# A change to a kernel

A Trainium2 kernel in raw Bass. Each change is traced through the code before it is run; then its result is given, and at the end why.

## The inputs

From the reference program:

~~~python
kernel_name = 'mk_seq_postln_d2_jaxref_r8_c25c16'
~~~

The reference program's inputs, by name, type and shape:

~~~text
L0_attn_x: float32 [8, 256, 128]
L0_attn_Wqkv: float32 [128, 384]
L0_attn_bqkv: float32 [384]
L0_attn_Wproj: float32 [128, 128]
L0_attn_bproj: float32 [128]
L0_ffn_W_exp: float32 [128, 512]
L0_ffn_b_exp: float32 [512]
L0_ffn_up_weights: float32 [9, 256, 2, 2]
L0_ffn_up_bias: float32 [512]
L0_ffn_down_weights: float32 [9, 256, 2, 2]
L0_ffn_W_con: float32 [512, 128]
L0_ffn_b_con: float32 [128]
L0_ffn_down_bias: float32 [128]
L1_attn_Wqa: float32 [128, 64]
L1_attn_Wqb: float32 [64, 128]
L1_attn_Wkva: float32 [128, 32]
L1_attn_Wkvb: float32 [32, 64]
L1_attn_Wout: float32 [128, 128]
L1_attn_bout: float32 [128]
L1_ffn_w_gate: int32 [384, 128]
L1_ffn_w_up: int32 [384, 128]
L1_ffn_w_down: int32 [128, 384]
~~~

## The kernel

This version passes the check below. Parts that the changes do not touch are left out, as marked.

~~~python
import numpy as np
import concourse.bass as bass
from concourse import mybir
from contextlib import ExitStack
NB = 8
T = 256
W = 128
P = 128
H = 16
D = W // H
TOK = NB * T
NT = TOK // P
QT = T // P
HU = 512
HC = HU // P
LOW = 7
HS = 384
SC = HS // P
DEQUANT = float(np.float32(1.0 / 127.0))
QLORA, KVLORA, KVH = 64, 32, 4
FT = 512
NF = TOK // FT
FS = FT // P
EPS = 1e-5
SCALE = float(D) ** -0.5
MASKED = -1e30
BATCHES = 2 * NB
HEADS = BATCHES * H
QUADS = HEADS // 4
STRIPS, GROUPS, STRIP = 4, 4, 32
PARTS, SPREADS = 2, 6
QK_RING, V_RING, E_RING, LN_RING, BANKS = 2, 3, 4, 3, 8
VCOL, VPAD, BLOCK = 32, 264, 32
FAC = 2 ** (LOW + 1) - 2
QUAD, LEAD = 4, 12
AT_MT, HURRY = (-4, 4), BATCHES - 2
AT_QK, AT_QK1, AT_ROPE, AT_HIGH, AT_LOW, AT_SPREAD, AT_CAST = (-44, -36), -48, -36, -32, -28, -24, (-16, -12)
AT_UP0, AT_GELU, AT_DN0, AT_LN0, AT_XT0 = (52, 52, 56, 56), 60, (64, 68), 72, 76
FFN1 = {b: ((40, 40, 48), 64, 68) for b in range(NB, BATCHES)}
FFN1.update({BATCHES - 4: ((40, 40, 52), 60, 68), BATCHES - 3: ((40, 44, 52), 60, 64),
             BATCHES - 2: ((36, 40, 40), 52, 56), BATCHES - 1: ((32, 32, 32), 40, 44)})
SHARED = range(NB, BATCHES - 4)
LATE_GATES = {(BATCHES - 3, 2): HEADS + 4, (BATCHES - 2, 0): HEADS + 8, (BATCHES - 2, 1): HEADS + 12, (BATCHES - 2, 2): HEADS + 12}
BXU, BXD, TURN, JOIN, BV, XB_AT, WF_AT, LATE = (4, 8), 16, 36, 36, 4, 16, 40, 0
AT_XB, AT_XB0 = 36, 88
FINAL = HEADS + 36
STEPS = range(0, FINAL, QUAD)
def batch_at(g, offset, layers=(0, 1)):
    b, rest = divmod(g - offset, H)
    return b if rest == 0 and 0 <= b < BATCHES and b // NB in layers else None
def attention_at(g, offset):
    for b in range(BATCHES):
        if g == H * b + offset + (QUAD if NB <= b < HURRY else 0):
            return b
    return None
def turned_at(g):
    for b in range(BATCHES):
        late = b % 2 == 0 if b < NB else b < BATCHES - 1
        if g == H * b + (AT_LN if b == BATCHES - 1 else AT_XT + QUAD if late else AT_XT):
            return b
    return None
def products_at(g):
    for b in range(BATCHES):
        first = 8 if b < NB and b % 2 == 0 else 12
        if g == H * b + first:
            return 2 * b
    b = attention_at(g, 16)
    return None if b is None else 2 * b + 1
AT_NORM, AT_PROJ, AT_LN, AT_XT = 20, 24, 28, 32
def projected_at(g):
    if g == 0:
        return 2
    for b in range(3, BATCHES):
        if g == H * b + (AT_QK[b % 2] if b < NB else AT_QK1):
            return b
    return None
def values_at(g):
    for b in range(1, BATCHES):
        if g == H * b - (4 if b <= NB else 8):
            return b
    return None
def ups_at(g):
    return [(b, c) for b in FFN1 for c in range(SC) if g == H * b + FFN1[b][0][c]]
def ffn1_at(g, i):
    for b in FFN1:
        if g == H * b + FFN1[b][i]:
            return b
    return None
def shared(i):
    return i // SC + NB in SHARED
def half_at(g, offsets):
    for t in range(2):
        if (b := batch_at(g, offsets[t])) is not None:
            return 2 * b + t
    return None
def order_of(m):
    return QUAD * (m // QUAD) + (m + 2) % QUAD + 1
def tile_at(g, offset):
    n, rest = divmod(g - offset, 2 * H)
    return n if rest == 0 and 0 <= n < NF else None
def block_kernel(nc, x_nat, x_t, wfirst, bfirst, wqk0, wv0, bqk0, bv0, wproj, bproj, u0, d0, fac_u, fac_d, bfw, bup, bcon, bdown,
                 wqa_t, wqb, wkva_t, wkvb, wout, bout, rope_c, rope_s, wi_all, const, causal, out):
    F32, F32R, I32 = mybir.dt.float32, mybir.dt.float32r, mybir.dt.int32
    ALU = mybir.AluOpType
    ACT = mybir.ActivationFunctionType
    AX = mybir.AxisListType
    ctx = ExitStack()
    with ctx:
        def sb(name, shape, dt=F32):
            return ctx.enter_context(nc.sbuf_tensor(name, shape, dt))
        def sem(name):
            return ctx.enter_context(nc.semaphore(name))
        wfirst_sb = sb("wfirst_sb", [P, GROUPS, 2, W])
        bfirst_sb = sb("bfirst_sb", [P, GROUPS, 2])
        wqk_sb = sb("wqk_sb", [P, 2, W])
        bqk_sb = sb("bqk_sb", [P, 2])
        wv_sb = sb("wv_sb", [P, W])
        bv_sb = sb("bv_sb", [P, 1])
        bv_all = sb("bv_all", [P, W])
        wproj_sb = sb("wproj_sb", [P, W])
        bproj_sb = sb("bproj_sb", [P, W])
        u_sb = sb("u_sb", [P, HC, W + 1])
        d_sb = sb("d_sb", [P, HC, W])
        up = [sb(f"up{i}", [P, HC, W + 1]) for i in range(2)]
        down = sb("down", [P, HC, W])
        own = sb("own", [P, HC, W + 1])
        other = sb("other", [P, HC, W + 1])
        room_a, room_c = sb("room_a", [P, 2 * GROUPS * T]), sb("room_c", [P, 4 * HC * FAC])
        def part(room, first, shape):
            size = int(np.prod(shape))
            names = "abcd"[:len(shape)]
            return room[:, first:first + size].rearrange(f"p ({' '.join(names)}) -> p {' '.join(names)}", **dict(zip(names, shape)))
        facs = [part(room_c, i * HC * FAC, [HC, FAC]) for i in range(2)]
        path = [part(room_c, (2 + i) * HC * FAC, [HC, FAC]) for i in range(2)]
        bfw_sb = sb("bfw_sb", [P, 2, 2, 2, HC])
        bup_sb = sb("bup_sb", [P, HC])
        bhid = sb("bhid", [P, HC])
        bcon_sb = sb("bcon_sb", [P, W])
        bdown_sb = sb("bdown_sb", [P, W])
        wup = sb("wup", [P, HU])
        wqa_sb = sb("wqa_sb", [QLORA, W])
        wqb_sb = sb("wqb_sb", [QLORA, W])
        wkva_sb = sb("wkva_sb", [KVLORA, W])
        wkvb_sb = sb("wkvb_sb", [KVLORA, 2 * W])
        wl1 = sb("wl1", [P, 3, W])
        wout_sb = sb("wout_sb", [P, W])
        bout_sb = sb("bout_sb", [P, W])
# ... lines 148 to 164 left out
        QK = sb("QK", [P, QK_RING, GROUPS, 2, T], F32R)
        V = sb("V", [P, V_RING, 4, VPAD])
# ... lines 167 to 171 left out
        E = sb("E", [P, E_RING, 4, 2 * T])
# ... lines 173 to 185 left out
        banks = [ctx.enter_context(nc.psum_tensor(f"bank{i}", [P, 512], F32)) for i in range(BANKS)]
# ... lines 187 to 191 left out
        idle_ready, first_ps, first_out, first_keys = sem("idle_ready"), sem("first_ps"), sem("first_out"), sem("first_keys")
        path_ready = [sem(f"path_ready{i}") for i in range(2)]
        mid_ready = sem("mid_ready")
        bx_ps, bx_out, bd_ps, bd_out = sem("bx_ps"), sem("bx_out"), sem("bd_ps"), sem("bd_out")
        up_ready, wup_ps, wup_ready, bhid_ready = sem("up_ready"), sem("wup_ps"), sem("wup_ready"), sem("bhid_ready")
        wl1_ps, wl1_ready, wf_ready = sem("wl1_ps"), sem("wl1_ready"), sem("wf_ready")
        pool_chain, dve_chain, act_chain = sem("pool_chain"), sem("dve_chain"), sem("act_chain")
        A = {n: sem(f"a_{n}") for n in (
            "qk_ps", "qk_out", "y_out", "rotated", "high_ready", "low_ready", "qk_ready", "v_ps", "v_ready", "sm_ps", "max_done", "mx_ready", "mt_ps", "mt_ready",
            "st_ps", "exp_done", "masked", "pv_ps", "turned", "rec_ready", "at_ready", "att_ready", "proj_ps",
            "res_done", "var_ready", "ln_ready", "xt_ps", "xt_ready", "xb_ready")}
        F0 = {n: sem(f"f0_{n}") for n in (
            "up_ps", "pre_ready", "hid_ready", "down_ps", "res_done", "var_ready", "ln_ready", "xt_ps", "xt_ready", "xb_ready")}
        F1 = {n: sem(f"f1_{n}") for n in (
            "up_ps", "th_ready", "gated", "product", "hid_ready", "down_ps", "res_done", "var_ready", "ln_ready")}
        spread_in = sem("spread_in")
        const_ready, mxp_clean = sem("const_ready"), sem("mxp_clean")
        swapped = [sem(f"swapped{i}") for i in range(2)]
        stored = [sem(f"stored{i}") for i in range(2)]
        def hidden_done(i):
            return (F1["product"], i + 1) if shared(i) else (F1["hid_ready"], i + 1 - SC * len(SHARED))
        def gate_done(i):
            return (F1["gated"], i + 1) if shared(i) else hidden_done(i)
        g_bank = {}
        block = ctx.enter_context(nc.Block())
        def over_partitions(vec):
            return vec.rearrange("(a n) -> a n", a=1).broadcast_to([P, W])
        def layer(b):
            return b // NB
        def place(m):
            b, h = divmod(m, H)
            return b, h // STRIPS, h % STRIPS
        @block.sync
        def _(sp):
            sp.dma_start(xt[:, 0:T], x_t[:, 0:T]).then_inc(ld["x0"], 16)
            sp.dma_start(wqk_sb[:, :, :], wqk0).then_inc(ld["qk"], 16)
            sp.dma_start(bqk_sb[:, :], bqk0).then_inc(ld["qk"], 16)
            sp.dma_start(xt[:, T:2 * T], x_t[:, T:2 * T]).then_inc(ld["x1"], 16)
            sp.dma_start(const_sb[:, :, :], const).then_inc(ld["id"], 16)
            sp.dma_start(xt[:, 2 * T:TOK], x_t[:, 2 * T:TOK]).then_inc(ld["x"], 16)
            sp.dma_start(wv_sb[:, :], wv0).then_inc(ld["v"], 16)
            loads = [(ld["up"], facs[0][:, :, :], fac_u), (ld["up"], u_sb[:, :, :], u0),
                     (ld["bv"], wproj_sb[:, :], wproj), (ld["bv"], bproj_sb[:, :], over_partitions(bproj)), (ld["bvc"], bv_sb[:, :], bv0)]
            for loaded, dst, src in loads:
                sp.dma_start(dst, src).then_inc(loaded, 16)
            late = [(ld["xb"], xb[:, :, :], x_nat)]
            late += [(ld["next"], dst[:, :], over_partitions(src))
                     for dst, src in ((bcon_sb, bcon), (bdown_sb, bdown), (bout_sb, bout))]
            late += [(ld["next"], wout_sb[:, :], wout)]
            late += [(ld["l1"], dst[:, :], src)
                     for dst, src in ((wqa_sb, wqa_t), (wqb_sb, wqb), (wkva_sb, wkva_t), (wkvb_sb, wkvb))]
            late += [(ld["rope"], ropec_sb[:, :, :], rope_c), (ld["rope"], ropes_sb[:, :, :], rope_s),
                     (ld["rope"], mask_sb[:, :], causal), (ld["gate"], wi[:, :, :], wi_all)]
            def spread(b):
                sp.wait_ge(A["low_ready"], b)
                if b > 1:
                    sp.wait_ge(A["qk_ready"], 2 * (b - 1))
                for t in range(PARTS):
                    sp.dma_start(spread_qk[3 * t:P:4, :, :, :], parts[:, b % 2, t, :, :]).then_inc(spread_in, 16)
                for t in range(PARTS):
                    for s in range(2):
                        sp.dma_start(spread_qk[1 + t:P:4, :, s, :], parts[:, b % 2, (s + t) % 2, s, :]).then_inc(spread_in, 16)
            spread(1)
            for loaded, dst, src in ((ld["bf"], bfw_sb[:, :, :, :, :], bfw), (ld["bf"], d_sb[:, :, :], d0),
                                     (ld["bf"], facs[1][:, :, :], fac_d), (ld["bf"], bup_sb[:, :], bup)):
                sp.dma_start(dst, src).then_inc(loaded, 16)
            for g in STEPS:
                if (b := batch_at(g, AT_SPREAD)) is not None and b >= 2:
                    spread(b)
                if (b := projected_at(g - QUAD)) is not None and layer(b) == 1:
                    sp.wait_ge(A["y_out"], b - NB + 1)
                    if b > NB:
                        sp.wait_ge(A["rotated"], b - NB)
                    for lo in range(0, P, STRIP // 2):
                        hi = lo ^ STRIP // 2
                        sp.dma_start(rs[lo:lo + STRIP // 2, :, :], ry[hi:hi + STRIP // 2, :, :]).then_inc(swapped[b % 2], 16)
                i = (g - LATE) // 2
                for loaded, dst, src in late[i:i + 2]:
                    sp.dma_start(dst, src).then_inc(loaded, 16)
                if (b := ffn1_at(g - QUAD, 2)) is not None:
                    i = b - NB
                    sp.wait_ge(F1["ln_ready"], i + 1)
                    done = N1["ln"][:, i % 2, :, :] if b < BATCHES - 1 else NL["ln"][:, 0, :, :]
                    sp.dma_start(out[:, i * QT:(i + 1) * QT, :], done).then_inc(stored[i % 2], 16)
            for i in range(2):
                sp.wait_ge(stored[i], 16 * NB // 2)
        @block.tensor
        def _(pe):
            last_reader = {}
            claimed = [0]
            def take(i, task, semaphore, value):
                if i in last_reader:
                    pe.wait_ge(*last_reader[i])
                last_reader[i] = (semaphore, value)
                g_bank[task] = banks[i]
                return banks[i]
            def claim(task, semaphore, value, g=0):
                i = claimed[0]
                claimed[0] += 1
                if g >= HEADS:
                    return take(i % BANKS, task, semaphore, value)
                assert i < QUAD
                if g + LEAD >= HEADS:
                    return take(QUAD + i, task, semaphore, value)
                if tile_at(g - QUAD, AT_GELU) is None:
                    i = ((0, 2, 3, 1) if g < NB * H else (2, 3, 0, 1))[i]
                return take(QUAD * (g // QUAD % 2) + i, task, semaphore, value)
            def max_scores(m, c):
                b, r, j = place(m)
                rows = slice(STRIP * j, STRIP * (j + 1))
                both = whole[rows, r, :, :] if b == 0 else QK[rows, b % QK_RING, r, :, :]
                if layer(b) == 0:
                    cols, keys = slice(c * T, (c + 1) * T), slice(0, T)
                else:
                    cols, keys = (slice(T, T + P), slice(0, P)) if c == 0 else (slice(0, T), slice(0, T))
                ins = nc.tensor.matmul(g_bank["max", m][:, cols], both[:, 0, c * P:(c + 1) * P], both[:, 1, keys], start=True, stop=True)
                if c == 0:
                    ins.then_inc(A["sm_ps"], 1)
            def exp_scores(m, c):
                b, r, j = place(m)
                rows = slice(STRIP * j, STRIP * (j + 1))
                both = whole[rows, r, :, :] if b == 0 else QK[rows, b % QK_RING, r, :, :]
                q0 = c * P if layer(b) == 1 else 0
                nc.tensor.matmul(g_bank["exp", m][:, c * T:(c + 1) * T - q0], both[:, 1, c * P:(c + 1) * P], both[:, 0, q0:T],
                                 start=(c == 0), stop=False)
            def less_maximum(m):
                b, r, j = place(m)
                rows = slice(STRIP * j, STRIP * (j + 1))
                ones, most = const_r[rows, 1 + r % 2, :], mt[rows, m // 8 % 2, :]
                if layer(b) == 0:
                    ins = nc.tensor.matmul(g_bank["exp", m][:, :].rearrange("p (c t) -> p c t", c=2), ones,
                                           most.unsqueeze(1).broadcast_to([STRIP, 2, T]), start=False, stop=True)
                else:
                    for c in range(2):
                        ins = nc.tensor.matmul(g_bank["exp", m][:, c * T:(c + 1) * T - c * P], ones, most[:, c * P:T],
                                               start=False, stop=(c == 1))
                ins.then_inc(A["st_ps"], 1)
            def banks_for_maxima(maxima, i):
                for m in maxima:
                    take(i % BANKS, ("max", m), A["max_done"], order_of(m))
                    i += 1
                for m in maxima:
                    b, r, j = place(m)
                    if b == 0 and m % QUAD == 2:
                        pe.wait_ge(first_out, 2 * r + 1)
                        if r == 0:
                            pe.wait_ge(first_keys, 1)
                    elif b and m % 8 == 2:
                        pe.wait_ge(A["qk_ready"], 2 * (b - 1) + m % H // 8 + 1)
            def banks_for_exps(exps, i):
                for m in exps:
                    take(i % BANKS, ("exp", m), A["exp_done"], m + 1)
                    i += 1
            def maxima_at_first(maxima, at):
                banks_for_maxima(maxima, at)
                for c in (1, 0):
                    for m in maxima:
                        max_scores(m, c)
            def first_exp_scores():
                banks_for_exps((0, 1), 2)
                for c in range(2):
                    for m in (0, 1):
                        exp_scores(m, c)
            def step_scores(g, at):
                ahead = range(g + LEAD, g + LEAD + QUAD)
                def come_off():
                    if g % 8 == 0:
                        pe.wait_ge(A["mt_ready"], g // 8 + 1)
                    for m in (g, g + 1):
                        less_maximum(m)
                if g == 0:
                    come_off()
                    banks_for_maxima(ahead[2:], at)
                    for c in (1, 0):
                        for m in ahead[2:]:
                            max_scores(m, c)
                else:
                    banks_for_maxima(ahead[2:], at)
                    banks_for_exps((g, g + 1), at + 2)
                    for long in range(2):
                        for m in ahead[2:]:
                            max_scores(m, 1 - long)
                        for m in (g, g + 1):
                            exp_scores(m, long)
                    come_off()
                banks_for_exps((g + 2, g + 3), at + QUAD + 2)
                for c in range(2):
                    for m in (g + 2, g + 3):
                        exp_scores(m, c)
                for m in (g + 2, g + 3):
                    less_maximum(m)
                banks_for_maxima(ahead[:2], at + QUAD)
                for c in (1, 0):
                    for m in ahead[:2]:
                        max_scores(m, c)
            def last_scores(g):
                banks_for_exps(range(g, g + QUAD), 0)
                if g % 8 == 0:
                    pe.wait_ge(A["mt_ready"], g // 8 + 1)
                for long in range(2):
                    for m in range(g, g + QUAD):
                        exp_scores(m, long)
                for m in range(g, g + QUAD):
                    less_maximum(m)
            def project_group(r, i):
                bank = take(i, ("first", r), first_out, 2 * r + 1)
                if r == 0:
                    keys = take(i + 1, "keys", first_keys, 1)
                    pe.wait_ge(ld["x0"], 16)
                    pe.wait_ge(ld["first"], 32)
                elif r == 1:
                    pe.wait_ge(ld["groups"], 16)
                for s in range(2):
                    to = keys if r == 0 and s == 1 else bank
                    ins = nc.tensor.matmul(to[:, s * T:(s + 1) * T], wfirst_sb[:, r, s, :], xt[:, 0:T], start=True, stop=True)
                ins.then_inc(first_ps, 1)
            def turn_maxima(n, bank):
                pe.wait_ge(A["mx_ready"], n + 1)
                if n == 0:
                    pe.wait_ge(const_ready, 1)
                for q in range(QT):
                    ins = nc.tensor.matmul(bank[:, q * P:(q + 1) * P], mxp[:, n % 2, q, :], const_r[:, 0, :], start=True, stop=True)
                ins.then_inc(A["mt_ps"], 1)
            def project(b, bank):
                if layer(b) == 0:
                    if b == 1:
                        pe.wait_ge(ld["x1"], 16)
# ... lines 419 to 421 left out
                elif b % 2 == 0:
                    pe.wait_ge(F0["xt_ready"], (b - NB) // 2 + 1)
                    if b == NB:
                        pe.wait_ge(wl1_ready, 1)
                w = wqk_sb if layer(b) == 0 else wl1
                for s in range(2):
                    ins = nc.tensor.matmul(bank[:, s * T:(s + 1) * T], w[:, s, :], xt[:, (b % NB) * T:(b % NB + 1) * T], start=True, stop=True)
                ins.then_inc(A["qk_ps"], 1)
            def project_values(b, bank):
                if b == 0:
                    pe.wait_ge(ld["v"], 16)
                x0 = (b % NB) * T
                for k in range(QT):
                    ins = nc.tensor.matmul(bank[:, k * P:(k + 1) * P], xt[:, x0 + k * P:x0 + (k + 1) * P],
                                           wv_sb[:, :] if layer(b) == 0 else wl1[:, 2, :], start=True, stop=True)
                ins.then_inc(A["v_ps"], 1)
            def turn_tokens(b, g):
                bank = claim(("xt", b), A["xt_ready"], b + 1, g)
                pe.wait_ge(A["ln_ready"], b + 1)
                for q in range(QT):
                    ins = nc.tensor.transpose(bank[:, q * P:(q + 1) * P], NA["ln"][:, b % LN_RING, q, :], id32[:, :])
                ins.then_inc(A["xt_ps"], 1)
            def project_out(b, g):
                bank = claim(("proj", b), A["res_done"], b + 1, g)
                pe.wait_ge(A["att_ready"], b + 1)
                if b == 0:
                    pe.wait_ge(ld["bv"], 32)
                elif b == NB:
                    pe.wait_ge(ld["next"], 64)
                for q in range(QT):
                    ins = nc.tensor.matmul(bank[:, q * P:(q + 1) * P], att[:, q * P:(q + 1) * P],
                                           (wproj_sb if layer(b) == 0 else wout_sb)[:, :], start=True, stop=True)
                ins.then_inc(A["proj_ps"], 1)
            pe.wait_ge(idle_ready, 1)
# ... lines 456 to 471 left out
            for g in STEPS:
# ... lines 473 to 478 left out
                if (b := projected_at(g)) is not None:
                    semaphore, value = (A["qk_out"], 2 * b) if layer(b) == 0 else (A["y_out"], b - NB + 1)
                    project(b, claim(("qk", b), semaphore, value, g))
                if (b := turned_at(g)) is not None and b < BATCHES - 1:
                    turn_tokens(b, g)
                if attention_at(g, AT_PROJ) == BATCHES - 1:
# ... lines 485 to 511 left out
                if (b := ffn1_at(g, 1)) is not None:
# ... lines 513 to 515 left out
                    for q in range(QT):
                        for c in range(SC):
                            if q == 0 and c == SC - 1 and b == BATCHES - 1:
                                pe.wait_ge(*hidden_done(SC * i + SC - 1))
                            ins = nc.tensor.matmul(bank[:, q * W:(q + 1) * W], hid1[:, i % 2, c, q * P:(q + 1) * P],
                                                   wf[:, 2, c * W:(c + 1) * W], start=(c == 0), stop=(c == SC - 1))
                    ins.then_inc(F1["down_ps"], 1)
                if turned_at(g) == BATCHES - 1:
                    turn_tokens(BATCHES - 1, g)
                if (b := attention_at(g, AT_PROJ)) is not None and b < BATCHES - 1:
                    project_out(b, g)
                if (b := values_at(g)) is not None:
                    project_values(b, claim(("v", b), A["v_ready"], b + 1, g))
                if (n := half_at(g, AT_MT)):
                    turn_maxima(n, claim(("mt", n), A["mt_ready"], n + 1, g))
                if (n := products_at(g)) is not None:
                    b, t = divmod(n, 2)
                    bank = claim(("pv", n), A["turned"], n + 1, g)
                    if layer(b) == 0:
                        pe.wait_ge(A["exp_done"], 8 * (n + 1))
                    else:
# ... lines 537 to 539 left out
                    for e in range(2):
                        if e == 1 and n == 2 * BATCHES - 1:
                            pe.wait_ge(A["masked"], 4 * (n - 2 * NB + 1))
                        for k in range(QT):
                            q0 = k * P if layer(b) == 1 else 0
                            for j in range(STRIPS):
                                col = VPAD * 2 * k + 256 * e + VCOL * (STRIPS * t + j)
                                values = V[:, b % V_RING, :, :].rearrange("p x c -> p (x c)")[:, col:col + VCOL]
                                ins = nc.tensor.matmul(bank[VCOL * j:VCOL * (j + 1), q0:T], values,
                                                       E[:, (2 * n + e) % E_RING, j, k * T:(k + 1) * T - q0],
                                                       start=(e == 0 and k == 0), stop=(e == 1 and k == QT - 1))
                    ins.then_inc(A["pv_ps"], 1)
                for half_tile in range(2):
# ... lines 553 to 561 left out
                                ins = nc.tensor.matmul(bank[:, i * W:(i + 1) * W], hid0[:, c, s * P:(s + 1) * P], down[:, c, :],
                                                       start=(c == 0), stop=(c == HC - 1))
                        ins.then_inc(F0["down_ps"], 1)
                if g == BV:
                    bank = claim("bv", bproj_ready, 1, g)
                    pe.wait_ge(bv_ready, 1)
                    pe.wait_ge(ld["bv"], 32)
                    nc.tensor.matmul(bank[:, 0:W], bv_all[:, :], wproj_sb[:, :], start=True, stop=True).then_inc(bv_ps, 1)
                if g == JOIN:
                    bank = claim("join", wl1_ready, 1, g)
                    pe.wait_ge(ld["l1"], 64)
                    nc.tensor.matmul(bank[:, 0:W], wqa_sb[:, :], wqb_sb[:, :], start=True, stop=True)
                    nc.tensor.matmul(bank[:, W:3 * W], wkva_sb[:, :], wkvb_sb[:, :], start=True, stop=True).then_inc(wl1_ps, 1)
                for i in range(2):
                    if g == BXU[i]:
                        bank = claim(("bxu", i), bx_out, i + 1, g)
                        pe.wait_ge(path_ready[0], 1)
                        for c in range(2):
                            ins = nc.tensor.matmul(bank[:, c * (W + 1):(c + 1) * (W + 1)], path[0][:, 2 * i + c, FAC - P:FAC],
                                                   u_sb[:, 2 * i + c, :], start=True, stop=True)
                        ins.then_inc(bx_ps, 1)
                if g == BXD:
                    bank = claim("bxd", bd_out, 1, g)
                    pe.wait_ge(path_ready[1], 1)
                    pe.wait_ge(mid_ready, 2)
                    for c in range(HC):
                        ins = nc.tensor.matmul(bank[:, c * W:(c + 1) * W], path[1][:, c, FAC - P:FAC], d_sb[:, c, :],
                                               start=True, stop=True)
                    ins.then_inc(bd_ps, 1)
                if g == TURN:
                    bank = claim("turn", wup_ready, 1, g)
                    pe.wait_ge(up_ready, 2)
                    for c in range(HC):
                        ins = nc.tensor.transpose(bank[:, c * P:(c + 1) * P], up[0][:, c, 0:W], id32[:, :])
                    ins.then_inc(wup_ps, 1)
        @block.scalar
        def _(act):
            act.dma_start(wfirst_sb[:, 0, :, :], wfirst[:, 0, :, :]).then_inc(ld["first"], 16)
            act.dma_start(bfirst_sb[:, :, :], bfirst).then_inc(ld["first"], 16)
            act.dma_start(wfirst_sb[:, 1:GROUPS, :, :], wfirst[:, 1:GROUPS, :, :]).then_inc(ld["groups"], 16)
            act.wait_ge(half_ready, 1)
            act.activation(warm[:, :], half[:, 0:1], ACT.Exp).then_inc(act_chain, 1)
            def copy_group(r):
                act.wait_ge(first_ps, r + 1)
                if r == 0:
                    act.wait_ge(ld["first"], 32)
                for s in range(1 if r == 0 else 2):
                    act.activation(whole[:, r, s, :], g_bank["first", r][:, s * T:(s + 1) * T], ACT.Identity,
                                   bias=bfirst_sb[:, r, s:s + 1]).then_inc(first_out, 1)
            def copy_maxima(n):
                act.wait_ge(A["mt_ps"], n + 1)
                if n >= 2:
                    act.wait_ge(A["st_ps"], 8 * (n - 1))
                act.activation(mt[:, n % 2, :], g_bank["mt", n][:, 0:T], ACT.Copy).then_inc(A["mt_ready"], 1)
            def copy_projection(b):
                act.wait_ge(A["qk_ps"], b)
                if layer(b) == 0:
                    if b > 1:
                        act.wait_ge(A["low_ready"], b - 1)
                    elif b == 1:
                        act.wait_ge(ld["qk"], 32)
                    for s in range(2):
                        act.activation(qk[:, s, :], g_bank["qk", b][:, s * T:(s + 1) * T], ACT.Identity,
                                       bias=bqk_sb[:, s:s + 1]).then_inc(A["qk_out"], 1)
                else:
                    if b > NB:
                        act.wait_ge(A["rotated"], b - NB)
                    act.activation(ry[:, :, :], g_bank["qk", b][:, :].rearrange("p (s t) -> p s t", s=2), ACT.Copy)\
                        .then_inc(A["y_out"], 1)
            def high_parts(b):
                if layer(b) == 0:
                    act.wait_ge(A["qk_out"], 2 * b)
                else:
                    act.wait_ge(A["rotated"], b - NB + 1)
                if b > 2:
                    act.wait_ge(A["qk_ready"], 2 * (b - 2))
                act.activation(parts[:, b % 2, 0, :, :].bitcast(F32R), qk[:, :, :], ACT.Copy).then_inc(A["high_ready"], 1)
            def copy_values(b):
                act.wait_ge(A["v_ps"], b + 1)
                if b >= V_RING:
                    act.wait_ge(A["pv_ps"], 2 * (b - V_RING + 1))
                elif b == 0:
                    act.wait_ge(v_clean, 3)
                values = V[:, b % V_RING, :, 0:256].rearrange("p x (s c) -> p x s c", c=VCOL)[:, :, :, 0:D]
                act.activation(values, g_bank["v", b][:, 0:T].rearrange("p (x s d) -> p x s d", x=4, d=D), ACT.Copy)\
                    .then_inc(A["v_ready"], 1)
            copy_group(0)
            copy_projection(1)
            high_parts(1)
            copy_group(1)
            copy_group(2)
            act.wait_ge(ld["id"], 16)
            act.activation(const_r[:, :, :], const_sb[:, :, :], ACT.Copy).then_inc(const_ready, 1)
            copy_group(3)
            copy_values(0)
            copy_maxima(0)
            for g in STEPS:
                for m in range(g, min(g + QUAD, HEADS)):
                    a, j = divmod(m, QUAD)
                    act.wait_ge(A["st_ps"], m + 1)
                    if a >= E_RING:
                        act.wait_ge(A["pv_ps"], (a - E_RING) // 2 + 1)
                    n = 2 * T if layer(m // H) == 0 else T + P
                    act.activation(E[:, a % E_RING, j, 0:n], g_bank["exp", m][:, 0:n], ACT.Exp, scale=SCALE)\
                        .then_inc(A["exp_done"], 1)
                if (n := half_at(g, AT_CAST)) is not None and layer(n // 2) == 1:
                    b, t = divmod(n, 2)
                    act.wait_ge(spread_in, 16 * SPREADS * b)
                    act.wait_ge(A["st_ps"], H * (b - QK_RING) + 8 * (t + 1))
                    act.activation(QK[:, b % QK_RING, 2 * t:2 * t + 2, :, :], spread_qk[:, 2 * t:2 * t + 2, :, :], ACT.Copy).then_inc(A["qk_ready"], 1)
                if (b := projected_at(g)) is not None:
                    copy_projection(b)
                if (b := turned_at(g)) is not None:
                    act.wait_ge(A["xt_ps"], b + 1)
                    x0 = (b % NB) * T
                    act.activation(xt[:, x0:x0 + T], g_bank["xt", b][:, 0:T], ACT.Copy).then_inc(A["xt_ready"], 1)
                if (n := tile_at(g, AT_XT0)) is not None:
                    act.wait_ge(F0["xt_ps"], n + 1)
                    act.activation(xt[:, n * FT:(n + 1) * FT], g_bank["xt0", n][:, :], ACT.Copy).then_inc(F0["xt_ready"], 1)
                for c in range(HC):
                    if (n := tile_at(g, AT_UP0[c])) is not None:
                        if n == 0 and c == 0:
                            act.wait_ge(bhid_ready, 1)
                        if n and c == 0:
                            act.wait_ge(F0["down_ps"], 2 * n)
                        act.wait_ge(F0["up_ps"], HC * n + c + 1)
                        act.activation(hid0[:, c, :], g_bank["up0", n, c][:, :], ACT.Identity, bias=bhid[:, c:c + 1]).then_inc(F0["pre_ready"], 1)
                for b, c in ups_at(g):
                    i = SC * (b - NB) + c
                    act.wait_ge(F1["up_ps"], i + 1)
                    if shared(i):
                        if c == 0 and b >= NB + 2:
                            act.wait_ge(F1["down_ps"], b - NB - 1)
                        act.activation(hid1[:, b % 2, c, :], g_bank["up1", b - NB, c][:, T:2 * T], ACT.Copy)
                    if i >= 2:
                        act.wait_ge(*gate_done(i - 2))
                    act.activation(th[:, i % 2, :], g_bank["up1", b - NB, c][:, 0:T], ACT.Tanh, scale=0.5)\
                        .then_inc(F1["th_ready"], 1)
                if (b := values_at(g)) is not None:
                    copy_values(b)
                if (n := half_at(g, AT_MT)):
                    copy_maxima(n)
                if (b := projected_at(g)) is not None and layer(b) == 0:
                    high_parts(b)
                if (b := batch_at(g, AT_HIGH, (1,))) is not None:
                    high_parts(b)
                if (n := tile_at(g, AT_GELU)) is not None:
                    act.wait_ge(F0["pre_ready"], HC * (n + 1))
                    act.activation(hid0[:, :, :], hid0[:, :, :], ACT.Gelu).then_inc(F0["hid_ready"], 1)
                if g == JOIN:
                    act.wait_ge(wl1_ps, 1)
                    act.activation(wl1[:, :, :], g_bank["join"][:, 0:3 * W].rearrange("p (s w) -> p s w", s=3), ACT.Copy)\
                        .then_inc(wl1_ready, 1)
                for i in range(2):
                    if g == BXU[i]:
                        act.wait_ge(bx_ps, i + 1)
                        act.activation(up[0][:, 2 * i:2 * i + 2, :],
                                       g_bank["bxu", i][:, 0:2 * (W + 1)].rearrange("p (c w) -> p c w", c=2), ACT.Copy).then_inc(bx_out, 1)
                if g == BXD:
                    act.wait_ge(bd_ps, 1)
                    act.activation(down[:, :, :], g_bank["bxd"][:, :].rearrange("p (c w) -> p c w", c=HC), ACT.Copy).then_inc(bd_out, 1)
                if g == TURN:
                    act.wait_ge(wup_ps, 1)
                    act.activation(wup[:, :], g_bank["turn"][:, :], ACT.Copy).then_inc(wup_ready, 1)
        @block.vector
        def _(dve):
            links = [0]
            def link(ins):
                links[0] += 1
                ins.then_inc(dve_chain, 1)
                dve.wait_ge(dve_chain, links[0])
            def statistics(N, first, n, var_ready):
                for s in range(first, first + n):
                    ins = nc.vector.bn_stats(N["stats"][:, s, :], N["r"][:, s, :])
                link(ins)
                for s in range(first, first + n):
                    ins = nc.vector.bn_aggr(N["mv"][:, s, :], N["stats"][:, s, :])
                ins.then_inc(var_ready, 1)
            nc.vector.memset(idle[:, :], 0.0).then_inc(idle_ready, 1)
            def normalise_last(N, parity, ln_ready):
                for s in range(QT):
                    ins = nc.vector.tensor_scalar(N["ln"][:, parity, s, :], N["r"][:, s, :], N["mv"][:, s, 0:1],
                                                  N["rstd"][:, s:s + 1], ALU.subtract, ALU.mult)
                ins.then_inc(ln_ready, 1)
            nc.vector.memset(V[:, :, :, :], 0.0).then_inc(v_clean, 1)
            dve.wait_ge(v_clean, 1)
            for e in range(2):
                for x in range(2):
                    ones = V[:, :, 2 * x + e, :][:, :, 16 - 7 * e:16 - 7 * e + 8 * VCOL - 15]
                    ins = nc.vector.memset(ones[:, :, 0:8 * VCOL - 15:VCOL], 1.0)
                ins.then_inc(v_clean, 1)
            def maximum(m):
                b, r, j = place(m)
                n = m // 8
                i = 2 * j + r % 2
                at = order_of(m)
                dve.wait_ge(A["sm_ps"], at)
                bank = g_bank["max", m]
                if layer(b) == 0:
                    ins = nc.vector.tensor_reduce(mx[:, n % 2, :, i], bank[:, :].rearrange("p (q k) -> p q k", q=QT),
                                                  AX.X, ALU.max, negate=True)
                else:
                    if at == NB * H + 1:
                        dve.wait_ge(ld["rope"], 48)
                    if at >= NB * H + 3:
                        dve.wait_ge(A["max_done"], at - 2)
                    for q, lo, hi in ((1, 0, T), (0, T, T + P)):
                        ins = nc.vector.tensor_tensor_reduce(
                            out=masked_s[:, at % 2, lo:hi], in0=bank[:, lo:hi], in1=mask_sb[:, T + lo - hi:T], scale=-1.0,
                            scalar=3.0e38, op0=ALU.add, op1=ALU.min, accum_out=mx[:, n % 2, q, i:i + 1])
                ins.then_inc(A["max_done"], 1)
            def part_maxima(n):
                dve.wait_ge(A["max_done"], 8 * (n + 1))
                if n >= 2:
                    dve.wait_ge(A["mt_ps"], n - 1)
                elif n == 0:
                    dve.wait_ge(mxp_clean, 1)
                found = mx[:, n % 2, :, :].rearrange("p q (j r) -> p q j r", r=2)
                high, low = [mxp[:, n % 2, :, :].rearrange("p q (j c) -> p q j c", c=STRIP)[:, :, :, i:2 * PARTS:PARTS] for i in range(PARTS)]
                link(nc.vector.tensor_copy(high, found))
                nc.vector.tensor_tensor(low, found, high.bitcast(F32), ALU.subtract).then_inc(A["mx_ready"], 1)
            def gate(b, c):
# ... lines 784 to 793 left out
                link(ins)
                if c == 0 and b >= NB + 2:
                    dve.wait_ge(F1["down_ps"], b - NB - 1)
                nc.vector.tensor_tensor(hid1[:, b % 2, c, :], bank[:, T:2 * T], gated[:, i % 2, :], ALU.mult)\
                    .then_inc(F1["hid_ready"], 1)
            def step_statistics(g):
                if (b := attention_at(g, AT_PROJ)) is not None:
                    dve.wait_ge(A["res_done"], b + 1)
                    statistics(NA, 0, QT, A["var_ready"])
                for half_tile in range(2):
                    if (n := tile_at(g, AT_DN0[half_tile])) is not None:
                        i = 2 * n + half_tile
                        dve.wait_ge(F0["res_done"], i + 1)
                        statistics(N0, 2 * half_tile, 2, F0["var_ready"])
# ... lines 808 to 815 left out
            for g in STEPS:
# ... lines 817 to 821 left out
                for m in (g + LEAD, g + LEAD + 1):
                    if g + LEAD < HEADS:
                        maximum(m)
                if g + LEAD < HEADS and (g + LEAD) % 8 == QUAD:
                    part_maxima((g + LEAD) // 8)
                if g == H * (BATCHES - 1) + AT_LN:
# ... lines 828 to 835 left out
                if (b := ffn1_at(g, 1)) is not None:
                    i = b - NB
                    dve.wait_ge(F1["down_ps"], i + 1)
                    dve.wait_ge(A["ln_ready"], b + 1)
                    if i and b < BATCHES - 1:
                        dve.wait_ge(F1["ln_ready"], i)
                    nc.vector.tensor_tensor((N1 if b < BATCHES - 1 else NL)["r"][:, :, :], g_bank["dn1", i][:, 0:T].rearrange("p (q w) -> p q w", q=QT),
                                            NA["ln"][:, b % LN_RING, :, :], ALU.add).then_inc(F1["res_done"], 1)
                if (b := attention_at(g, AT_PROJ)) is not None:
                    dve.wait_ge(A["proj_ps"], b + 1)
                    if layer(b) == 0 and b % 2 == 0:
                        dve.wait_ge(xb0_ready, b // 2 + 1)
                    if layer(b) == 1 and b % 2 == 0:
                        dve.wait_ge(F0["xb_ready"], (b - NB) // 2 + 1)
                    if b:
# ... lines 851 to 905 left out
        def _(pool):
            links = [0]
            def link(ins):
                links[0] += 1
                ins.then_inc(pool_chain, 1)
                pool.wait_ge(pool_chain, links[0])
            def inverse(N, n):
                link(nc.gpsimd.tensor_scalar(N["ve"][:, :], N["mv"][:, :, 1], 1.0, EPS, ALU.mult, ALU.add))
                return nc.gpsimd.tensor_tensor(N["rstd"][:, :], N["ve"][:, :], half[:, 0:n], ALU.pow)
            def normalise(N, n, parity, ln_ready):
                nc.gpsimd.tensor_scalar(N["nm"][:, :], N["mv"][:, :, 0], -1.0, 0.0, ALU.mult, ALU.add)
                link(inverse(N, n))
                for s in range(n):
                    ins = nc.gpsimd.tensor_scalar(N["ln"][:, parity, s, :], N["r"][:, s, :], N["nm"][:, s:s + 1],
                                                  N["rstd"][:, s:s + 1], ALU.add, ALU.mult)
                ins.then_inc(ln_ready, 1)
# ... lines 922 to 934 left out
            def mix(src, dst, c, stage, n, done):
                def weight(i, chunks=slice(0, HC)):
                    w = bfw_sb[:, c, stage, i, chunks].unsqueeze(2)
                    return w.broadcast_to([P, w.shape[1], n])
                nc.gpsimd.tensor_tensor(own[:, :, 0:n], src, weight(0), ALU.mult)
                pairs = (slice(0, HC, 2), slice(1, HC, 2)) if stage == 0 else (slice(0, 2), slice(2, HC))
                for here, there in (pairs, pairs[::-1]):
                    ins = nc.gpsimd.tensor_tensor(other[:, here, 0:n], src[:, there], weight(1, here), ALU.mult)
                link(ins)
                ins = nc.gpsimd.tensor_tensor(dst, own[:, :, 0:n], other[:, :, 0:n], ALU.add)
                ins.then_inc(done, 1)
            nc.gpsimd.memset(half[:, :], -0.5).then_inc(half_ready, 1)
            nc.gpsimd.memset(mxp[:, :, :, :].bitcast(F32), 0.0).then_inc(mxp_clean, 1)
            def low_parts(b):
                pool.wait_ge(A["high_ready"], b)
                nc.gpsimd.tensor_tensor(parts[:, b % 2, 1, :, :], qk[:, :, :], parts[:, b % 2, 0, :, :], ALU.subtract)\
                    .then_inc(A["low_ready"], 1)
# ... lines 952 to 954 left out
            for g in STEPS:
                if (n := half_at(g, AT_CAST)) is not None and 1 <= n // 2 < NB:
                    b, t = divmod(n, 2)
                    pool.wait_ge(spread_in, 16 * SPREADS * b)
# ... lines 959 to 977 left out
                if g == H * (BATCHES - 1) + AT_LN:
                    pool.wait_ge(A["var_ready"], BATCHES)
                    inverse(NA, QT).then_inc(last_ready, 1)
                if (b := ffn1_at(g, 2)) is not None and b >= HURRY:
                    pool.wait_ge(F1["var_ready"], b - NB + 1)
                    inverse(N1 if b < BATCHES - 1 else NL, QT).then_inc(last_ready, 1)
                for b, c in ups_at(g - QUAD):
                    i = SC * (b - NB) + c
                    if shared(i):
                        pool.wait_ge(F1["gated"], i + 1)
                        nc.gpsimd.tensor_tensor(hid1[:, b % 2, c, :], hid1[:, b % 2, c, :], gated[:, i % 2, :], ALU.mult)\
                            .then_inc(F1["product"], 1)
                if (b := attention_at(g, AT_LN)) is not None and b < BATCHES - 1:
                    if b == 0:
                        pool.wait_ge(half_ready, 1)
# ... lines 993 to 1010 left out
                if (n := tile_at(g, AT_XB0)) is not None:
                    pool.wait_ge(F0["ln_ready"], n + 1)
                    nc.gpsimd.tensor_tensor(xb[:, FS * n:FS * (n + 1), :], N0["ln"][:, n % 2, :, :],
                                            bout_sb[:, :].unsqueeze(1).broadcast_to([P, FS, W]), ALU.add).then_inc(F0["xb_ready"], 1)
                if (b := ffn1_at(g, 2)) is not None and b < HURRY:
                    i = b - NB
                    pool.wait_ge(F1["var_ready"], i + 1)
                    if i >= 2:
                        pool.wait_ge(stored[i % 2], 16 * (i // 2))
                    normalise(N1, QT, i % 2, F1["ln_ready"])
                if (b := batch_at(g, AT_ROPE, (1,))) is not None:
                    if b == NB:
                        pool.wait_ge(ld["rope"], 48)
# ... lines 1024 to 1027 left out
                    nc.gpsimd.tensor_tensor(qk[:, :, :], ry[:, :, :], rs[:, :, :], ALU.add).then_inc(A["rotated"], 1)
                if (b := batch_at(g, AT_LOW)) is not None and b > 1:
                    low_parts(b)
                if (n := tile_at(g, XB_AT)) is not None:
# ... lines 1032 to 1061 left out
def _features():
    j, d, g = np.meshgrid(np.arange(STRIPS), np.concatenate([np.arange(0, D, 2), np.arange(1, D, 2)]), np.arange(GROUPS), indexing="ij")
    return d.ravel(), (STRIPS * g + j).ravel()
def _value_order():
    e, s, j, d = (x.ravel() for x in np.meshgrid(np.arange(2), np.arange(2), np.arange(STRIPS), np.arange(D), indexing="ij"))
    j2, s2, e2, d2 = (x.ravel() for x in np.meshgrid(np.arange(STRIPS), np.arange(2), np.arange(2), np.arange(D), indexing="ij"))
    return (8 * s + 4 * e + j, d), (8 * s2 + 4 * e2 + j2) * D + d2
# ... lines 1069 to 1098 left out
def _pair_layout(up_weights, down_weights):
    f = np.arange(HU)
    out = np.empty((HU, 2, 2, 2), np.float32)
    for i in range(2):
        s = LOW + i
        k, j = (f >> (s + 1) << s) + f % (1 << s), f >> s & 1
        out[:, 0, i, 0], out[:, 0, i, 1] = up_weights[s, k, j, j], up_weights[s, k, j, 1 - j]
        out[:, 1, i, 0], out[:, 1, i, 1] = down_weights[s, k, j, j], down_weights[s, k, 1 - j, j]
    return out.reshape(HC, P, 2, 2, 2).transpose(1, 2, 3, 4, 0)
# ... lines 1108 to 1144 left out
_ORDER = ["x_nat", "x_t", "wfirst", "bfirst", "wqk0", "wv0", "bqk0", "bv0", "wproj", "bproj", "u0", "d0", "fac_u", "fac_d", "bfw", "bup", "bcon",
          "bdown", "wqa_t", "wqb", "wkva_t", "wkvb", "wout", "bout", "rope_c", "rope_s", "wi_all", "const", "causal"]
def kernel(**inputs):
    import concourse.bacc as bacc
    from concourse.bass_utils import run_bass_kernel_spmd
    arrays = _arrays({k: np.asarray(v) for k, v in inputs.items()})
    arrays = {k: np.ascontiguousarray(arrays[k]) for k in _ORDER}
    nc = bacc.Bacc("TRN2", target_bir_lowering=False, num_devices=1)
    args = [nc.dram_tensor(k, v.shape, mybir.dt.from_np(v.dtype), kind="ExternalInput").ap() for k, v in arrays.items()]
    out = nc.dram_tensor("out", (P, NT, W), mybir.dt.float32, kind="ExternalOutput").ap()
    block_kernel(nc, *args, out)
    res = run_bass_kernel_spmd(nc, [arrays], core_ids=[0]).results[0]["out"]
    return res.transpose(1, 0, 2).reshape(NB, T, W)
~~~

## The check

Each version is built for the chip and then run in the instruction-level simulator with its race detector on. The run must end, and the outputs must be finite and agree with the reference within bounds. A version can fail by a data race, a semaphore race, a deadlock, NaN or inf, wrong values, a read of memory that it has not written, or a refusal by the build. The simulator fills memory that was never written with NaN and refuses most reads of bytes that still belong to an earlier tile. The race detector takes semaphore waits and drains, with what follows from them, as order. Queue order serves between TensorE's matmuls and transposes, except in the row-tile case below; on another engine it does not order a compute instruction's write after an earlier compute instruction's read, whatever the distance. It also counts as data races, when nothing orders them, two engines on one PSUM bank and 32-partition quadrant, reads included; two matmuls from different row tiles of one tiling mode into one bank and quadrant; and two Pool instructions in which different Q7 cores both read or both write the same 16 partitions, the cores being counted from each operand's start partition. A wait on an engine's compute instruction covers its earlier compute instructions. Most reads of SBUF or PSUM bytes last written under another tensor's name are refused, padding included.

## Change 1, to the kernel above

~~~diff
--- before.py
+++ after.py
@@ -34,12 +34,12 @@
 FAC = 2 ** (LOW + 1) - 2
 QUAD, LEAD = 4, 12
 AT_MT, HURRY = (-4, 4), BATCHES - 2
-AT_QK, AT_QK1, AT_ROPE, AT_HIGH, AT_LOW, AT_SPREAD, AT_CAST = (-44, -36), -48, -36, -32, -28, -24, (-16, -12)
+AT_QK, AT_QK1, AT_ROPE, AT_HIGH, AT_LOW, AT_SPREAD, AT_CAST = (-44, -36), -48, -36, -32, -28, -24, (-20, -16)
 AT_UP0, AT_GELU, AT_DN0, AT_LN0, AT_XT0 = (52, 52, 56, 56), 60, (64, 68), 72, 76
 FFN1 = {b: ((40, 40, 48), 64, 68) for b in range(NB, BATCHES)}
 FFN1.update({BATCHES - 4: ((40, 40, 52), 60, 68), BATCHES - 3: ((40, 44, 52), 60, 64),
              BATCHES - 2: ((36, 40, 40), 52, 56), BATCHES - 1: ((32, 32, 32), 40, 44)})
-SHARED = range(NB, BATCHES - 4)
+SHARED = range(NB, BATCHES - 3)
 LATE_GATES = {(BATCHES - 3, 2): HEADS + 4, (BATCHES - 2, 0): HEADS + 8, (BATCHES - 2, 1): HEADS + 12, (BATCHES - 2, 2): HEADS + 12}
 BXU, BXD, TURN, JOIN, BV, XB_AT, WF_AT, LATE = (4, 8), 16, 36, 36, 4, 16, 40, 0
 AT_XB, AT_XB0 = 36, 88
@@ -294,7 +294,7 @@
                 if g + LEAD >= HEADS:
                     return take(QUAD + i, task, semaphore, value)
                 if tile_at(g - QUAD, AT_GELU) is None:
-                    i = ((0, 2, 3, 1) if g < NB * H else (2, 3, 0, 1))[i]
+                    i = (0, 2, 3, 1)[i]
                 return take(QUAD * (g // QUAD % 2) + i, task, semaphore, value)
             def max_scores(m, c):
                 b, r, j = place(m)
~~~

### Trace

1. The hunks.
   - `AT_CAST` goes from (-16, -12) to (-20, -16). It sets the steps at which Pool (layer 0) and ScalarE (layer 1) write `QK` and raise `A["qk_ready"]`.
   - `SHARED` goes from `range(8, 12)` to `range(8, 13)`. It affects `hid1`, `gated`, and the `F1` "gated", "product" and "hid_ready" counts for batch 12.
   - `claim` uses the order (0, 2, 3, 1) in layer 1 too, instead of (2, 3, 0, 1). It affects which PSUM bank a claimed task gets.

2. `AT_CAST` in `half_at`: `batch_at(g, offsets[t])` needs `divmod(g - offset, H)` with rest 0, so g = 16b + offset.
   - Middle trip, b = 5: formerly g = 64 and 68, now 60 and 64.
   - Last trip, b = 15: formerly 224 and 228, now 220 and 224.
   - First trip, b = 1: formerly t = 0 at g = 0 and t = 1 at g = 4. Now t = 0 falls at g = -4 and t = 1 at g = 0.

3. Does any step run at g = -4? `STEPS = range(0, FINAL, QUAD)` starts at 0. At g = 0, t = 0 gives `divmod(20, 16)` = (1, 4), which is rejected; t = 1 gives (1, 0), so n = 3. The Pool guard `1 <= n // 2 < NB` admits n = 3, but n = 2 never occurs. Three Pool lines before the loop are left out. They are unchanged, and the old loop already did n = 2 at g = 0, so nothing printed supplies it.

4. Who else writes `QK[:, 1, 0:2]`? ScalarE's cast requires `layer(n // 2) == 1`, so it starts at b = 8. Slot 1 is first used by b = 1, and b = 4 is its next writer. Groups 0 and 1 of slot 1 therefore have no earlier owner and no writer.

5. Who reads them, and does a wait hold the read back? At TensorE step g = 4, `ahead` is 16 to 19 and `banks_for_maxima(ahead[2:], at)` takes m = 18. There m % 8 == 2 gives `pe.wait_ge(A["qk_ready"], 2 * (b - 1) + m % H // 8 + 1)` = 1. Pool's n = 3 cast at g = 0, once `spread_in` reaches 96, raises `qk_ready` to 1. That wait passes on the wrong half. `max_scores(18, 1)` then reads `QK[rows, 1, 0, ...]`, with `place(18)` = (1, 0, 2). Those bytes were never written and hold the simulator's NaN fill.

6. What follows if the run went on? At g = 12, m = 26 waits for `qk_ready` 2. Pool's b = 2, t = 0 cast (g = 12) waits for `spread_in` 192. On SP, `spread(2)` waits for `A["qk_ready"]` of 2(b - 1) = 2. The count stands at 1, so SP, Pool and TensorE wait on one another. This is a certain hang, but it comes after the read at g = 4.

7. Layer 1 casts, taken alone: b = 8, t = 0 is at g = 108 on ScalarE. `spread(8)` is at SP step 104, and `low_parts(8)` at Pool step 100. `high_parts(8)` at ScalarE step 96 precedes 108, and the b = 7 casts are at 92 and 96, so no cycle arises here. The ring wait `H * (b - QK_RING) + 8 * (t + 1)` is 88 for t = 0; ScalarE has passed st_ps 112 by then. The old `QK` reads are covered.

8. `SHARED`: is any count left stale? `hidden_done` subtracts `SC * len(SHARED)` = 15, so batch 13's first chunk, i = 15, waits for `hid_ready` 1, and batch 12's last, i = 14, for `product` 15. Batch 12's ups come at 232, 232 and 244, and Pool's products one step later, at 236, 236 and 248. `LATE_GATES` names only batches 13 and 14. The body of `gate` is partly left out; the printed counts agree.

9. Bank order: (0, 2, 3, 1) remains a permutation within four banks, and `take` waits on `last_reader[i]` before each reuse. That orders TensorE against the previous reader of the bank, so no PSUM conflict appears. Part of the step's task order is left out, so a slower wait cannot be sized.

10. Weighing: the lost n = 2 cast holds on every schedule. Its first consequence is a TensorE read of never-written `QK` bytes at step 4, with NaN in the scores, ahead of the certain hang at step 12. The forecast is a failure by reading unwritten memory; should the read itself go unreported, NaN or the hang would be what shows.

Verdict before the run: it reads memory that it has not written, or goes out of bounds (chance of passing: 3 in 100).

### Result

The version read memory that it had not written, or went out of bounds.

~~~text
RuntimeError: Attempt to read data for sbuf tensor QK (id: 50) accessed memory that's uninitialized
~~~

## Trying a fix

Steps 3 and 5 found this: the uninitialised `QK` read fits batch 1, t = 0, whose `AT_CAST` step is -4. A repair must supply that cast before n = 3; Pool's first step can reuse the existing cast body and keep -20 and -16 elsewhere.

~~~diff
--- before.py
+++ after.py
@@ -954,5 +954,5 @@
             paths(0)
             for g in STEPS:
-                if (n := half_at(g, AT_CAST)) is not None and 1 <= n // 2 < NB:
+                for n in [n for s in ((-QUAD, 0) if g == 0 else (g,)) if (n := half_at(s, AT_CAST)) is not None and 1 <= n // 2 < NB]:
                     b, t = divmod(n, 2)
                     pool.wait_ge(spread_in, 16 * SPREADS * b)
~~~

At g = 0 Pool now casts n = 2 and then n = 3, so `qk_ready` reaches 1 for the right half and 2 before `spread(2)` needs it. Both wait only for the spread of batch 1 as far as printed. Every other step still casts at most one half. The left-out body must tolerate a loop in place of the `if`. The remaining risk is a later fault from `SHARED` or the bank order, which the early stop hid. Chance of passing: 77 in 100.

The patched version passed the check.

The pass confirms that the missing cast was the fault. The patch cures it: Pool casts n = 2 and then n = 3 at g = 0 through the existing body. That this left-out body could serve a loop was a guess, which the run bears out. All three edits of the change stay, though none was tested alone, and the check asked for no other repair; the patched version was not run on a chip.

## Why change 1 failed

A wait for a count does not tell which half raised it: it guards a half only if the count cannot be met without that half's cast. Before the change, n = 2 at g = 0 preceded n = 3 at g = 4.

By the code a chip would be harmed too: the scores would use whatever SBUF held, and SP's `spread(2)` and Pool would wait on each other (not run).

The trace in hindsight. The forecast was right. Step 3 decided it, with step 5 following the short count to the read.

False, step 4: "b = 4 is its next writer" of slot 1; `QK_RING` is 2, so it is b = 3. False, step 7: "is 88 for t = 0"; 16·(8 - 2) + 8 is 104. ScalarE has passed 112 by then, so its conclusion stands.

Step 5's rise of `qk_ready` rests on left-out Pool lines, and the message does not name the reading instruction. False, step 6: "SP, Pool and TensorE wait on one another"; by the printed waits the cycle is SP and Pool alone, and TensorE only waits for Pool's count. That hang was not run. Steps 8 and 9 are settled for the simulator: the patched version keeps the new `SHARED` and the bank order.

To carry over. When a step offset in a schedule is moved, check that every batch's step still lies inside the loop's range, and whether a counting wait could be met by a later increment when the one it stands for is never issued.
